# A change to a kernel

A Trainium2 kernel in raw Bass. Each change is traced through the code before it is run; then its result is given, and at the end why.

## The inputs

From the reference program:

~~~python
kernel_name = 'mk_seq_postln_d2_jaxref_r8_e5ca85'
~~~

The reference program's inputs, by name, type and shape:

~~~text
L0_attn_x: float32 [4, 512, 256]
L0_ffn_w_up_q: int32 [1024, 256]
L0_ffn_w_up_scale: float32 [1024, 4]
L0_ffn_b_up: float32 [1024]
L0_ffn_w_up_lora_a: float32 [256, 16]
L0_ffn_w_up_lora_b: float32 [16, 1024]
L0_ffn_w_down_q: int32 [256, 1024]
L0_ffn_w_down_scale: float32 [256, 16]
L0_ffn_b_down: float32 [256]
L0_ffn_w_down_lora_a: float32 [1024, 16]
L0_ffn_w_down_lora_b: float32 [16, 256]
L1_attn_W_key: float32 [64, 256]
L1_attn_W_value: float32 [64, 256]
L1_attn_W_output: float32 [256, 64]
L1_attn_W_shift: float32 [256, 256]
L1_attn_gate: float32 [256]
L1_attn_time_decay: float32 [64]
L1_attn_time_first: float32 [64]
L1_attn_ln_gamma: float32 [256]
L1_attn_ln_beta: float32 [256]
L1_ffn_gate_w: float32 [256, 8]
L1_ffn_w1: float32 [8, 256, 128]
L1_ffn_b1: float32 [8, 128]
L1_ffn_w2: float32 [8, 128, 256]
L1_ffn_b2: float32 [8, 256]
L1_ffn_shared_w1: float32 [256, 256]
L1_ffn_shared_b1: float32 [256]
L1_ffn_shared_w2: float32 [256, 256]
L1_ffn_shared_b2: float32 [256]
~~~

## The kernel

This version passes the check below. Parts that the changes do not touch are left out, as marked.

~~~python
from contextlib import ExitStack
import concourse.bass as bass
from concourse import mybir
F32 = mybir.dt.float32
F32R = mybir.dt.float32r
I32 = mybir.dt.int32
ALU = mybir.AluOpType
ACT = mybir.ActivationFunctionType
AX = mybir.AxisListType
P = 128
EPS = 1e-5
BLOCK = 64
RING = 3
FILLER = -3.0e38
TAKEN = 3.0e38
LN_SUMS, LN_STATS, LN_AGGR, LN_DONE = 2, 6, 10, 14
def post_ln_kernel(nc, x, up_q, up_scale, b_up, up_a, up_b, dn_q, dn_scale, b_down, dn_a, dn_b,
                   w_key, w_value, w_output, w_shift, gate, time_decay, time_first, ln_gamma,
                   ln_beta, gate_w, w1, b1, w2, b2, sw1, sb1, sw2, sb2, out):
    B, T, D = x.shape
    H = up_q.shape[0]
    R = up_a.shape[1]
    S = w_key.shape[0]
    E = gate_w.shape[1]
    DT, TT, HT = D // P, T // P, H // P
    SHT = sw1.shape[1] // P
    NU = E + SHT
    assert (D, T, S, E, w1.shape[2], B) == (256, 512, 64, 8, P, 4)
    with ExitStack() as ctx:
        def sb(name, shape, dt=F32):
            return ctx.enter_context(nc.sbuf_tensor(name, shape, dt))
        def pair(name, shape):
            return sb(name + "_hi", shape, F32R), sb(name + "_lo", shape, F32R)
        def sem(name):
            return ctx.enter_context(nc.semaphore(name))
        def f32(ap):
            return ap.bitcast(F32)
        bank = {n: ctx.enter_context(nc.psum_tensor(n, [P, 512], F32))
# ... lines 39 to 43 left out
        def tok(banks, t):
            return banks[t // 2][:, (t % 2) * D:(t % 2 + 1) * D]
# ... lines 46 to 51 left out
        gw_hl = pair("gate_w", [P, DT, E])
        w1_hl = pair("w1_w", [P, E, DT, P])
        w2_hl = pair("w2_w", [P, E, D])
        sw1_hl = pair("sw1_w", [P, DT, SHT * P])
        sw2_hl = pair("sw2_w", [P, SHT, D])
        b2_hl = pair("b2_rows", [P, D])
# ... lines 58 to 63 left out
        stage_q = sb("stage_q", [P, HT * D + DT * H])
        stage_lora = sb("stage_lora", [P, 3 * H])
        stage_sw = sb("stage_sw", [P, 2 * T])
        def view(buf, at, *shape):
            n = shape[0] * (shape[1] if len(shape) > 1 else 1) * (shape[2] if len(shape) > 2 else 1)
            ap = buf[:, at:at + n]
            if len(shape) == 2:
                return ap.rearrange("p (a b) -> p a b", a=shape[0])
            if len(shape) == 3:
                return ap.rearrange("p (a b c) -> p a b c", a=shape[0], b=shape[1])
            return ap
        w1r = view(stage_moe, 0, E, DT, P)
        w2r = view(stage_moe, E * D, E, D)
        GB = 4
# ... lines 78 to 96 left out
        sw1r = view(stage_sw, 0, DT, SHT * P)
        sw2r = view(stage_sw, T, SHT, D)
# ... lines 99 to 110 left out
        gwr = sb("gwr", [P, DT, E])
        b2r = sb("b2r", [P, D])
# ... lines 113 to 119 left out
        xin = sb("xin", [P, TT, D])
        x_hl = pair("x_or_x2T", [P, TT * D])
        x2T_hl = [p[:].rearrange("p (t n) -> p t n", t=DT) for p in x_hl]
        x_hl = [p[:].rearrange("p (t n) -> p t n", t=TT) for p in x_hl]
# ... lines 124 to 151 left out
        ld_x = sem("ld_x")
# ... lines 153 to 161 left out
        fold_v = sem("fold_v")
# ... lines 163 to 172 left out
        l1_hi = sem("l1_hi")
        l1_lo = sem("l1_lo")
        wsplit = sem("wsplit")
        t_ps = {n: sem(f"ps_{n}") for n in ("xT", "x1T", "x2T", "zT", "x3T")}
        t_hi = {n: sem(f"hi_{n}") for n in t_ps}
        t_lo = {n: sem(f"lo_{n}") for n in t_ps}
        ln = {n: sem(f"ln{n}") for n in range(1, 6)}
        ln_eps = {n: sem(f"ln_eps{n}") for n in range(1, 6)}
        ln_r = {n: sem(f"ln_rstd{n}") for n in range(1, 6)}
        x_parts = sem("x_parts")
        energy_ps = sem("energy_ps")
        soft_v = sem("soft_v")
        soft_e = sem("soft_e")
        PT_ps = sem("PT_ps")
        PT_hi = sem("PT_hi")
        PT_lo = sem("PT_lo")
        attn_ps = sem("attn_ps")
        res1 = sem("res1")
        hid_ps = sem("hid_ps")
# ... lines 192 to 196 left out
        shift_ps = sem("shift_ps")
# ... lines 198 to 207 left out
        g_bc = sem("g_bc")
        mhid_ps = sem("mhid_ps")
        mhid_r = sem("mhid_r")
        mhid_g = sem("mhid_g")
        mhid_hi = sem("mhid_hi")
        mhid_lo = sem("mhid_lo")
        moe_ps = sem("moe_ps")
        LN_OF = {1: (attn_ps, Mb), 2: (ffn_ps, Db), 3: (shift_ps, Mb), 4: (out_ps, Mb),
                 5: (moe_ps, Db)}
        N_GATE, N_SOFT, N_KV = 21, 5, 3
        L0 = [("x_split",), ("xT",), ("energy",), ("softmax",), ("PT",), ("attn",),
              ("ln_stats", 1), ("ln_apply", 1), ("x1T",)]
        L1 = [("x2T",), ("shift",), ("ln_stats", 3), ("ln_apply", 3), ("zT",), ("kv",), ("wkv",),
              ("outp",), ("ln_stats", 4), ("ln_apply", 4), ("x3T",), ("logits",), ("gating",),
              ("gT",)]
        def units(b, up, down, n, before=(), after=()):
            res = [(up, b, k) for k in range(LAG)] + list(before)
            for k in range(n):
                res += ([(up, b, k + LAG)] if k + LAG < n else []) + [(down, b, k)]
            return res
        LAG = 2
        def dense(m, f):
            res = []
            if m is not None:
                res = units(m, "eup", "edown", NU, before=[("gbias", m)])
            if f is not None:
                rest = units(f, "up", "down", HT)
                if m is not None:
                    res[-2:] = [rest[0], res[-2], rest[1], res[-1]]
                    rest = rest[LAG:]
            if m is not None:
                res += [("ln_stats", m, 5), ("ln_apply", m, 5)]
            if f is not None:
                res += rest + [("ln_stats", f, 2), ("ln_apply", f, 2)]
            return res
        def of(b, steps):
            return [(s[0], b, *s[1:]) for s in steps]
        def woven(main, side, at):
            res = []
            for i, s in enumerate(main):
                res.append(s)
                res += [side[n] for n, a in enumerate(at) if a == i]
            return res
        PLAN = {
            "start": [("x_split", 0), ("xT", 0), ("energy", 0), ("fold_up", 0), ("softmax", 0), ("PT", 0),
                      ("attn", 0), ("ln_stats", 0, 1), ("fold_down", 0), ("ln_apply", 0, 1), ("x1T", 0),
                      ("fold_l1", 0)],
            "first": [0, 1, 3, 4, 5, 7, 9, 11, 16],
            "second": [0, 1, 2, 3, 4, 5, 6, 7, 9, 10, 11, 12, 14, 17],
            "L0": [0, 1, 2, 4, 6, 8, 10, 11, 13],
            "L1": [14, 15, 17, 18, 20, 24, 25, 27, 30, 31, 33, 34, 36, 38],
            "last": [0, 1, 3, 4, 6, 7, 8, 10, 12, 13, 15, 16, 18, 20],
            "moe": 12,
        }
        PROLOGUE = PLAN["start"] + woven(dense(None, 0), of(1, L0), PLAN["first"])
        PROLOGUE.insert(len(PLAN["start"]) + PLAN["moe"], ("fold_moe", 0))
        PROLOGUE += woven(dense(None, 1), of(0, L1), PLAN["second"])
        def middle(i):
            return woven(dense(i - 1, i + 1), of(i + 1, L0) + of(i, L1), PLAN["L0"] + PLAN["L1"])
        LAST = woven(dense(B - 2, None), of(B - 1, L1), PLAN["last"]) + dense(B - 1, None)
        def slot(b):
            return 1 if isinstance(b, int) and b == B - 1 else 0
        def run(eng, ops):
            for s in PROLOGUE:
                if s[0] in ops:
                    ops[s[0]](*s[1:])
            for i in range(1, B - 1):
                for s in middle(i):
                    if s[0] in ops:
                        ops[s[0]](*s[1:])
            for s in LAST:
                if s[0] in ops:
                    ops[s[0]](*s[1:])
        block = ctx.enter_context(nc.Block())
        @block.sync
        def _(sp):
            def load_x(b):
                sp.dma_start(xin[:], x[b].rearrange("(t p) d -> p t d", p=P)).then_inc(ld_x, 16)
            load_x(0)
            sp.dma_start(upq, up_q.rearrange("(k p) d -> p k d", p=P)).then_inc(ld_up, 16)
            sp.dma_start(ups[:], up_scale.rearrange("(k p) c -> p k c", p=P)).then_inc(ld_up, 16)
            sp.wait_ge(zeroed, 1)
            sp.dma_start(upa[:, :, 0:R], up_a.rearrange("(t p) r -> p t r", p=P)).then_inc(ld_up, 16)
            sp.dma_start(upb[0:R, :], up_b).then_inc(ld_up, 16)
            sp.dma_start(bup_c[:], b_up.rearrange("(k p) -> p k", p=P),
                         allow_slow_non_contiguous=True).then_inc(ld_up, 16)
            sp.dma_start(dnq, dn_q.rearrange("(t p) h -> p t h", p=P)).then_inc(ld_dn, 16)
            sp.dma_start(dns[:], dn_scale.rearrange("(t p) c -> p t c", p=P)).then_inc(ld_dn, 16)
            sp.dma_start(dna[:, :, 0:R], dn_a.rearrange("(k p) r -> p k r", p=P)).then_inc(ld_dn, 16)
            sp.dma_start(dnb[0:R, :], dn_b).then_inc(ld_dn, 16)
            sp.dma_start(w1r, w1.rearrange("e (t p) h -> p e t h", p=P)).then_inc(ld_moe, 16)
            sp.dma_start(w2r, w2.rearrange("e p d -> p e d")).then_inc(ld_moe, 16)
            sp.dma_start(sw1r, sw1.rearrange("(t p) h -> p t h", p=P)).then_inc(ld_moe, 16)
            sp.dma_start(sw2r, sw2.rearrange("(t p) d -> p t d", p=P)).then_inc(ld_moe, 16)
            sp.dma_start(b2r[1:1 + E, :], b2).then_inc(ld_moe, 16)
            sp.dma_start(b2r[1 + E:1 + 2 * E, :], b2).then_inc(ld_moe, 16)
            sp.dma_start(b2r[1 + 2 * E:2 + 2 * E, :], sb2.rearrange("(a d) -> a d", a=1)).then_inc(ld_moe, 16)
            sp.dma_start(b1_c[:, 0:E], b1.rearrange("e p -> p e"),
                         allow_slow_non_contiguous=True).then_inc(ld_moe, 16)
            sp.dma_start(b1_c[:, E:NU], sb1.rearrange("(k p) -> p k", p=P),
                         allow_slow_non_contiguous=True).then_inc(ld_moe, 16)
            sp.dma_start(gwr[:], gate_w.rearrange("(t p) e -> p t e", p=P)).then_inc(ld_moe, 16)
            sp.wait_ge(ln[1], LN_SUMS)
            load_x(1)
            def save(b):
                sp.wait_ge(ln[5], b * LN_DONE + LN_DONE)
                sp.dma_start(out[b].rearrange("(t p) d -> p t d", p=P), obuf[:]).then_inc(saved, 16)
            for i in range(1, B - 1):
                sp.wait_ge(ln[1], i * LN_DONE + LN_SUMS)
                sp.dma_start(xin[:], x.rearrange("b (t p) d -> b p t d", p=P)[bass.ds(i + 1, 1)].rearrange("a p t d -> (a p) t d")).then_inc(ld_x, 16)
                sp.wait_ge(ln[5], (i - 1) * LN_DONE + LN_DONE)
                sp.dma_start(out.rearrange("b (t p) d -> b p t d", p=P)[bass.ds(i - 1, 1)].rearrange("a p t d -> (a p) t d"), obuf[:]).then_inc(saved, 16)
            for b in (B - 2, B - 1):
                save(b)
            sp.wait_ge(saved, 16 * (B + 1))
        @block.gpsimd
        def _(pool):
            g = nc.gpsimd
            g.memset(ident[:], 0.0).then_inc(id_ready, 1)
            pool.wait_ge(id_ready, 1)
            g.affine_select(out=ident[:], in_=ident[:], compare_op=ALU.not_equal, fill=1.0, base=0,
                            pattern=[[-1, P]], channel_multiplier=1).then_inc(id_ready, 1)
            for zero in (upa, upb, dna, dnb, b2r[:]):
                op = g.memset(zero, 0.0)
            op.then_inc(zeroed, 1)
            g.memset(mhalf[:], -0.5).then_inc(const_ready, 1)
            g.memset(logit[:], FILLER).then_inc(const_ready, 1)
            def x_split(b):
                pool.wait_ge(ld_x, b * 16 + 16)
                if not (isinstance(b, int) and b < 2):
                    pool.wait_ge(shift_ps, (b - 2) * 2 + 2)
                g.tensor_copy(x_hl[0][:], xin[:]).then_inc(x_parts, 1)
                pool.wait_ge(x_parts, b * 2 + 1)
                g.tensor_tensor(x_hl[1][:], xin[:], f32(x_hl[0][:]), ALU.subtract).then_inc(x_parts, 1)
            def ln_stats(b, n):
                if n == 1:
                    pool.wait_ge(const_ready, 3)
                pool.wait_ge(ln[n], b * LN_DONE + LN_AGGR)
                g.tensor_scalar(veps[:], mv[n][:, :, 1], EPS, None, ALU.add).then_inc(ln_eps[n], 1)
                pool.wait_ge(ln_eps[n], b + 1)
                g.tensor_tensor(rstd[n][:], veps[:], mhalf[:], ALU.pow).then_inc(ln_r[n], 1)
            def bias_row(b):
                pool.wait_ge(ld_bc, 16 * 5)
                if isinstance(b, int) and b == 0:
                    pool.wait_ge(dn_lo, 4)
                else:
                    pool.wait_ge(ln[2], (b - 1) * LN_DONE + LN_SUMS)
                pool.wait_ge(ln[1], b * LN_DONE + LN_DONE)
                for t in range(TT):
                    op = g.tensor_tensor(x1res[:, t, :], x1[:, t, :], bdown_bc[:], ALU.add)
                    op.then_inc(res1, 1)
            def keep_row(b):
                pool.wait_ge(fold_a, 3)
                pool.wait_ge(fold_v, 8)
                pool.wait_ge(ln[2], b * LN_DONE + LN_DONE)
                for t in range(TT):
                    g.tensor_tensor(x2keep[:, t, :], x2[:, t, :], keep_bc[:], ALU.mult).then_inc(keep2, 1)
            def fold_moe(_):
                pool.wait_ge(ld_moe, 16 * 10)
                parts = [(gw_hl, gwr), (b2_hl, b2r), (w1_hl, w1r), (w2_hl, w2r), (sw1_hl, sw1r),
                         (sw2_hl, sw2r)]
                for n, (hl, raw) in enumerate(parts):
                    g.tensor_copy(hl[0][:], raw[:]).then_inc(wsplit, 1)
                    pool.wait_ge(wsplit, 2 * n + 1)
                    g.tensor_tensor(hl[1][:], raw[:], f32(hl[0][:]), ALU.subtract).then_inc(wsplit, 1)
            def fold_l1(_):
                pool.wait_ge(l1_ps, 2)
                g.memset(gA[:], 0.0).then_inc(const_ready, 1)
                pool.wait_ge(const_ready, 4)
                g.memset(gA[:, :, 1 + 2 * E:2 + 2 * E], 1.0).then_inc(const_ready, 1)
                g.memset(gB[:], 0.0).then_inc(const_ready, 1)
            def gT(b):
                pool.wait_ge(gT_sb, b * 3 + 1)
                for e in range(GB):
                    g.drain()
                    g.partition_broadcast(gbc[:, e, :], gAT[32 * e:32 * e + 1, :],
                                          channels=P).then_inc(g_bc, 1)
                g.drain()
            def eup(b, k):
                if k + GB < E:
                    pool.wait_ge(gT_sb, b * 3 + 2)
                    pool.wait_ge(mhid_g, b * E + k + 1)
                    g.drain()
                    g.partition_broadcast(gbc[:, k, :], gBT[32 * k:32 * k + 1, :],
                                          channels=P).then_inc(g_bc, 1)
                    g.drain()
            def ln_apply(b, n):
                if n == 1:
                    bias_row(b)
                if n == 2:
                    keep_row(b)
            run(pool, {"x_split": x_split, "ln_stats": ln_stats, "ln_apply": ln_apply, "gT": gT,
                       "eup": eup, "fold_moe": fold_moe, "fold_l1": fold_l1})
        @block.scalar
        def _(act):
            a = nc.scalar
            for dst, src in ((bdown_bc, b_down), (gate_bc, gate), (gamma_bc, ln_gamma),
                             (beta_bc, ln_beta)):
                act.dma_start(dst[:], src.rearrange("(a d) -> a d", a=1).to_broadcast((P, D))).then_inc(ld_bc, 16)
            act.dma_start(gate_c[:, 0:DT], gate.rearrange("(t p) -> p t", p=P),
                          allow_slow_non_contiguous=True).then_inc(ld_bc, 16)
            act.dma_start(shr[:], w_shift.rearrange("(t p) d -> p t d", p=P)).then_inc(ld_l1, 16)
            act.dma_start(kvr[0:S, :], w_value).then_inc(ld_l1, 16)
            act.dma_start(kvr[S:2 * S, :], w_key).then_inc(ld_l1, 16)
            act.dma_start(wor[:, :, 0:S], w_output.rearrange("(t p) s -> p t s", p=P)).then_inc(ld_l1, 16)
            act.dma_start(wor[:, :, S:2 * S], w_output.rearrange("(t p) s -> p t s", p=P)).then_inc(ld_l1, 16)
            act.dma_start(tdec[0:S, 0:1], time_decay.rearrange("(s a) -> s a", a=1)).then_inc(ld_l1, 16)
            act.dma_start(tdec[S:2 * S, 0:1], time_first.rearrange("(s a) -> s a", a=1)).then_inc(ld_l1, 16)
            def turned(name, hl, b):
                for t in range(DT):
                    act.wait_ge(t_ps[name], b * DT + t + 1)
                    a.activation(hl[0][:, t, :], Tb[t][:], ACT.Copy).then_inc(t_hi[name], 1)
            def softmax(b):
                act.wait_ge(soft_v, b * N_SOFT + 2)
                for i in range(DT):
                    a.activation(prob[:, i, :], Mb[0][:, i * D:(i + 1) * D], ACT.Exp, bias=nmx[:, i:i + 1],
                                 accum_out=esum[:, i:i + 1]).then_inc(soft_e, 1)
            def PT(b):
                act.wait_ge(PT_ps, b + 1)
                a.activation(PT_hl[0][:].rearrange("p t d -> p (t d)"), Mb[1][:], ACT.Copy).then_inc(PT_hi, 1)
            def fold_up(_):
                act.wait_ge(lora_t, 1)
                a.activation(upaT[:], Db[1][:, 0:D], ACT.Copy).then_inc(lora_sb, 1)
                for i in range(2):
                    act.wait_ge(lora_t, 2 + i)
                    a.activation(dnaT[:, i * 512:(i + 1) * 512], Ub[i][:], ACT.Copy).then_inc(lora_sb, 1)
                for n in range(4):
                    act.wait_ge(up_ps, n + 1)
                    a.activation(up_hl[0][:, n // 2, (n % 2) * 512:(n % 2 + 1) * 512], (Db + Ub)[n][:],
                                 ACT.Copy).then_inc(up_hi, 1)
            def fold_down(_):
                for n in range(4):
                    act.wait_ge(dn_ps, n + 1)
                    a.activation(dn_hl[0][:, 2 * n:2 * n + 2, :].rearrange("p k d -> p (k d)"),
                                 (Db + Ub)[n][:], ACT.Copy).then_inc(dn_hi, 1)
                act.wait_ge(ld_bc, 16 * 5)
                a.activation(gate_bc[:], gate_bc[:], ACT.Tanh, scale=0.5).then_inc(fold_a, 1)
                a.activation(gate_c[:, DT:2 * DT], gate_c[:, 0:DT], ACT.Tanh, scale=0.5).then_inc(fold_a, 1)
                act.wait_ge(ld_l1, 16 * 7)
                a.activation(tdec[:, 1:2], tdec[:, 0:1], ACT.Exp).then_inc(fold_a, 1)
            def fold_l1(_):
                act.wait_ge(l1_ps, 1)
                a.activation(sh_hl[0][:].rearrange("p t d -> p (t d)"), Mb[0][:], ACT.Copy).then_inc(l1_hi, 1)
                act.wait_ge(l1_ps, 2)
                a.activation(kv_hl[0][:].rearrange("p t d -> p (t d)"), Mb[1][:, 0:D], ACT.Copy).then_inc(l1_hi, 1)
                a.activation(wo_hl[0][:], Mb[1][:, D:2 * D], ACT.Copy).then_inc(l1_hi, 1)
            def up(b, k):
                act.wait_ge(hid_ps, b * HT + k + 1)
                a.activation(rbuf[(NU + k) % RING], Ub[k % 2][:], ACT.Relu, bias=bup_c[:, k:k + 1]).then_inc(hid_r, 1)
                act.wait_ge(hid_r, b * HT + k + 1)
                a.activation(r_hi[(NU + k) % RING][:], rbuf[(NU + k) % RING], ACT.Copy).then_inc(hid_hi, 1)
            def kv(b):
                act.wait_ge(kv_ps, b + 1)
                a.activation(tanh_k[S:2 * S, :], Mb[0][S:2 * S, :], ACT.Tanh, bias=kvc[S:2 * S, 1:2],
                             scale=0.5).then_inc(kv_act, 1)
                act.wait_ge(kv_act, b * 2 + 1)
                a.activation(ex_k[0:S, :], tanh_k[S:2 * S, :], ACT.Exp, bias=kvc[S:2 * S, 2:3],
                             scale=kvc[S:2 * S, 2:3]).then_inc(kv_act, 1)
            def states_hi(b):
                act.wait_ge(kv_v, b * N_KV + 2)
                a.activation(st_hl[0:S, :], states[0:S, :], ACT.Copy).then_inc(st_hi, 1)
            def gating(b):
                act.wait_ge(gate_v, b * N_GATE + 11)
                a.activation(gexp[:], gexp[:], ACT.Exp).then_inc(gate_e, 1)
            def gT(b):
                act.wait_ge(gT_ps, b * 2 + 1)
                a.activation(gAT, Tb[0][:], ACT.Copy).then_inc(gT_sb, 1)
                act.wait_ge(gT_ps, b * 2 + 2)
                a.activation(gBT, Tb[1][:], ACT.Copy).then_inc(gT_sb, 1)
                a.activation(gAT_r[:], Tb[0][:], ACT.Copy).then_inc(gT_sb, 1)
            def eup(b, k):
                r = k % RING
                act.wait_ge(mhid_ps, b * NU + k + 1)
                a.activation(rbuf[r], Ub[k % 2][:], ACT.Gelu, bias=b1_c[:, k:k + 1]).then_inc(mhid_r, 1)
                if k < E:
                    act.wait_ge(mhid_g, b * E + k + 1)
                else:
                    act.wait_ge(mhid_r, b * NU + k + 1)
                a.activation(r_hi[r][:], rbuf[r], ACT.Copy).then_inc(mhid_hi, 1)
            run(act, {
                "xT": lambda b: turned("xT", xT_hl, b), "x1T": lambda b: turned("x1T", x1T_hl, b),
                "x2T": lambda b: turned("x2T", x2T_hl, b), "zT": lambda b: turned("zT", zT_hl, b),
                "x3T": lambda b: turned("x3T", x3T_hl[slot(b)], b), "softmax": softmax, "PT": PT,
                "fold_up": fold_up, "fold_down": fold_down, "fold_l1": fold_l1, "up": up, "kv": kv,
                "wkv": states_hi, "gating": gating, "gT": gT, "eup": eup})
        @block.vector
        def _(dve):
            v = nc.vector
            v.memset(pad[:], 0.0).then_inc(saved, 16)
            v.memset(decay[:], 1.0).then_inc(const_ready, 1)
            def turned(name, hl, b):
                for t in range(DT):
                    dve.wait_ge(t_hi[name], b * DT + t + 1)
                    v.tensor_tensor(hl[1][:, t, :], Tb[t][:], f32(hl[0][:, t, :]), ALU.subtract).then_inc(t_lo[name], 1)
            def ln_stats(b, n):
                ready, banks = LN_OF[n]
                y = {1: x1, 2: x2, 3: z, 4: x3[slot(b)], 5: obuf}[n]
                res = {1: xin, 2: x1res, 3: x2keep, 4: x2, 5: x3[slot(b)]}[n]
                base = b * LN_DONE
                if n == 2:
                    dve.wait_ge(res1, b * TT + TT)
                if n == 3:
                    dve.wait_ge(keep2, b * TT + TT)
                if n == 5:
                    dve.wait_ge(saved, b * 16 + 16)
                for i in range(2):
                    dve.wait_ge(ready, b * 2 + i + 1)
                    v.tensor_tensor(y[:, 2 * i:2 * i + 2, :].rearrange("p t d -> p (t d)"), banks[i][:],
                                    res[:, 2 * i:2 * i + 2, :].rearrange("p t d -> p (t d)"),
                                    ALU.add).then_inc(ln[n], 1)
                for t in range(TT):
                    dve.wait_ge(ln[n], base + t // 2 + 1)
                    v.bn_stats(stats[:, t, :], y[:, t, :]).then_inc(ln[n], 1)
                for t in range(TT):
                    dve.wait_ge(ln[n], base + LN_SUMS + TT)
                    v.bn_aggr(mv[n][:, t, :], stats[:, t, :]).then_inc(ln[n], 1)
            def ln_apply(b, n):
                dst = {1: x1, 2: x2, 3: z, 4: x3[slot(b)], 5: obuf}[n]
                dve.wait_ge(ln_r[n], b + 1)
                for t in range(TT):
                    v.tensor_scalar(dst[:, t, :], dst[:, t, :], mv[n][:, t, 0:1], rstd[n][:, t:t + 1],
                                    ALU.subtract, ALU.mult).then_inc(ln[n], 1)
            def softmax(b):
                base = b * N_SOFT
                dve.wait_ge(energy_ps, b + 1)
                v.tensor_reduce(mx[:], Mb[0][:].rearrange("p (i j) -> p i j", i=DT), AX.X, ALU.max).then_inc(soft_v, 1)
                dve.wait_ge(soft_v, base + 1)
                v.tensor_scalar(nmx[:], mx[:], -1.0, None, ALU.mult).then_inc(soft_v, 1)
                dve.wait_ge(soft_e, b * DT + DT)
                v.reciprocal(erec[:], esum[:]).then_inc(soft_v, 1)
                dve.wait_ge(soft_v, base + 3)
                for i in range(DT):
                    v.tensor_scalar(prob[:, i, :], prob[:, i, :], erec[:, i:i + 1], None, ALU.mult).then_inc(soft_v, 1)
            def PT(b):
                dve.wait_ge(PT_hi, b + 1)
                v.tensor_tensor(PT_hl[1][:].rearrange("p t d -> p (t d)"), Mb[1][:],
                                f32(PT_hl[0][:]).rearrange("p t d -> p (t d)"), ALU.subtract).then_inc(PT_lo, 1)
            def dequant(dst, q, scale, n):
                v.scalar_tensor_tensor(
                    out=dst.rearrange("p k (c j) -> p (k c) j", j=BLOCK),
                    in0=q.rearrange("p k (c j) -> p (k c) j", j=BLOCK), scalar=-7.5,
                    in1=scale[:].rearrange("p k (c a) -> p (k c) a", a=1).to_broadcast((P, n, BLOCK)),
                    op0=ALU.add, op1=ALU.mult).then_inc(fold_v, 1)
            def fold_up(_):
                dve.wait_ge(ld_up, 16 * 5)
                dequant(wq, upq, ups, HT * D // BLOCK)
                for n in range(4):
                    dst = (slice(None), n // 2, slice((n % 2) * 512, (n % 2 + 1) * 512))
                    dve.wait_ge(up_hi, n + 1)
                    v.tensor_tensor(up_hl[1][dst], (Db + Ub)[n][:], f32(up_hl[0][dst]), ALU.subtract).then_inc(up_lo, 1)
            def fold_down(_):
                dve.wait_ge(ld_dn, 16 * 4)
                dequant(wqd, dnq, dns, DT * H // BLOCK)
                for n in range(4):
                    dve.wait_ge(dn_hi, n + 1)
                    v.tensor_tensor(dn_hl[1][:, 2 * n:2 * n + 2, :].rearrange("p k d -> p (k d)"), (Db + Ub)[n][:],
                                    f32(dn_hl[0][:, 2 * n:2 * n + 2, :]).rearrange("p k d -> p (k d)"),
                                    ALU.subtract).then_inc(dn_lo, 1)
                dve.wait_ge(fold_a, 2)
                v.tensor_scalar(gate_c[:, 0:DT], gate_c[:, DT:2 * DT], 0.5, 0.5, ALU.mult, ALU.add).then_inc(fold_v, 1)
                v.tensor_scalar(keep_bc[:], gate_bc[:], -0.5, 0.5, ALU.mult, ALU.add).then_inc(fold_v, 1)
                dve.wait_ge(ld_l1, 16 * 7)
                dve.wait_ge(fold_v, 4)
                for t in range(DT):
                    v.tensor_scalar(shr[:, t, :], shr[:, t, :], gate_c[:, t:t + 1], None, ALU.mult).then_inc(fold_v, 1)
                v.tensor_tensor(kvb, kvr[:], beta_bc[:], ALU.mult).then_inc(fold_v, 1)
                v.tensor_tensor(kvr[:], kvr[:], gamma_bc[:], ALU.mult).then_inc(fold_v, 1)
                dve.wait_ge(fold_v, 8)
                v.tensor_reduce(kvc[:, 0:1], kvb, AX.X, ALU.add).then_inc(fold_v, 1)
                dve.wait_ge(fold_v, 9)
                v.tensor_scalar(kvc[:, 1:2], kvc[:, 0:1], 0.5, None, ALU.mult).then_inc(fold_v, 1)
                dve.wait_ge(fold_a, 3)
                v.tensor_scalar(kvc[:, 2:3], tdec[:, 1:2], -0.5, None, ALU.mult).then_inc(fold_v, 1)
                dve.wait_ge(const_ready, 3)
                v.tensor_scalar(decay[0:S, :], decay[0:S, :], tdec[0:S, 1:2], None, ALU.mult).then_inc(fold_v, 1)
            def fold_l1(_):
                dve.wait_ge(l1_hi, 1)
                v.tensor_tensor(sh_hl[1][:].rearrange("p t d -> p (t d)"), Mb[0][:],
                                f32(sh_hl[0][:]).rearrange("p t d -> p (t d)"), ALU.subtract).then_inc(l1_lo, 1)
                dve.wait_ge(l1_hi, 3)
                v.tensor_tensor(kv_hl[1][:].rearrange("p t d -> p (t d)"), Mb[1][:, 0:D],
                                f32(kv_hl[0][:]).rearrange("p t d -> p (t d)"), ALU.subtract).then_inc(l1_lo, 1)
                v.tensor_tensor(wo_hl[1][:], Mb[1][:, D:2 * D], f32(wo_hl[0][:]), ALU.subtract).then_inc(l1_lo, 1)
            def up(b, k):
                dve.wait_ge(hid_hi, b * HT + k + 1)
                r = (NU + k) % RING
                v.tensor_tensor(r_lo[r][:], rbuf[r], f32(r_hi[r][:]), ALU.subtract).then_inc(hid_lo, 1)
            def recur(b):
                dve.wait_ge(kv_act, b * 2 + 2)
                if isinstance(b, int) and b == 0 or True:
                    dve.wait_ge(fold_v, 12)
                v.scalar_tensor_tensor(out=wkv[0:S, :], in0=Mb[0][0:S, :], scalar=kvc[0:S, 0:1],
                                       in1=ex_k[0:S, :], op0=ALU.add, op1=ALU.mult).then_inc(kv_v, 1)
                dve.wait_ge(kv_v, b * N_KV + 1)
                v.tensor_tensor_scan(states[0:S, :], decay[0:S, :], wkv[0:S, :], 0.0, ALU.mult, ALU.add).then_inc(kv_v, 1)
                dve.wait_ge(st_hi, b + 1)
                v.tensor_tensor(st_hl[S:2 * S, :], states[0:S, :], f32(st_hl[0:S, :]), ALU.subtract).then_inc(kv_v, 1)
            def gating(b):
                base, n = b * N_GATE, [0]
                def step(op):
                    op.then_inc(gate_v, 1)
                    n[0] += 1
                def settle():
                    dve.wait_ge(gate_v, base + n[0])
# ... lines 612 to 643 left out
            def eup(b, k):
                r = k % RING
                if k < E:
                    dve.wait_ge(mhid_r, b * NU + k + 1)
                    dve.wait_ge(g_bc, b * E + k + 1)
                    v.tensor_tensor(rbuf[r], rbuf[r], gbc[:, k % GB, :], ALU.mult).then_inc(mhid_g, 1)
                dve.wait_ge(mhid_hi, b * NU + k + 1)
                v.tensor_tensor(r_lo[r][:], rbuf[r], f32(r_hi[r][:]), ALU.subtract).then_inc(mhid_lo, 1)
            run(dve, {
                "xT": lambda b: turned("xT", xT_hl, b), "x1T": lambda b: turned("x1T", x1T_hl, b),
                "x2T": lambda b: turned("x2T", x2T_hl, b), "zT": lambda b: turned("zT", zT_hl, b),
                "x3T": lambda b: turned("x3T", x3T_hl[slot(b)], b), "softmax": softmax, "PT": PT,
                "ln_stats": ln_stats, "ln_apply": ln_apply, "fold_up": fold_up, "fold_down": fold_down,
                "fold_l1": fold_l1, "up": up, "wkv": recur, "gating": gating, "eup": eup})
        @block.tensor
        def _(pe):
            mm = nc.tensor.matmul
            def three(dst, w_hl, m_hl, cols, rows, first, last):
                for i, (w, m) in enumerate(((0, 0), (0, 1), (1, 0))):
                    op = mm(dst, w_hl[w][cols], m_hl[m][rows], start=first and i == 0,
                            stop=last and i == 2, skip_group_check=True)
                return op
            def turn(src, name, after, b, count):
                for t in range(DT):
                    for c in range(TT):
                        if t == 0:
                            pe.wait_ge(after, b * count + count - TT + c + 1)
                        op = nc.tensor.transpose(Tb[t][:, c * P:(c + 1) * P], src[:, c, t * P:(t + 1) * P], ident[:])
                    op.then_inc(t_ps[name], 1)
            def xT(b):
                pe.wait_ge(id_ready, 2)
                pe.wait_ge(ld_x, b * 16 + 16)
                if not (isinstance(b, int) and b < 2):
                    pe.wait_ge(gT_sb, (b - 2) * 3 + 3)
                for t in range(DT):
                    for c in range(TT):
                        op = nc.tensor.transpose(Tb[t][:, c * P:(c + 1) * P], xin[:, c, t * P:(t + 1) * P], ident[:])
                    op.then_inc(t_ps["xT"], 1)
            def energy(b):
                pe.wait_ge(x_parts, b * 2 + 2)
                for i in range(DT):
                    for c in range(TT):
                        op = three(Mb[0][:, i * D:(i + 1) * D], x_hl, x_hl, (slice(None), c, slice(i * P, (i + 1) * P)),
                                   (slice(None), c, slice(None)), c == 0, c == TT - 1)
                op.then_inc(energy_ps, 1)
            def PT(b):
                pe.wait_ge(soft_v, b * N_SOFT + 5)
                for j in range(DT):
                    for i in range(DT):
                        op = nc.tensor.transpose(Mb[1][:, j * D + i * P:j * D + (i + 1) * P],
                                                 prob[:, i, j * P:(j + 1) * P], ident[:])
                op.then_inc(PT_ps, 1)
            def attn(b):
                pe.wait_ge(PT_lo, b + 1)
                pe.wait_ge(t_lo["xT"], b * DT + DT)
                for c in range(TT):
                    for j in range(DT):
                        op = three(tok(Mb, c), xT_hl, PT_hl, (slice(None), j, slice(c * P, (c + 1) * P)),
                                   (slice(None), j, slice(None)), j == 0, j == DT - 1)
                    if c % 2:
                        op.then_inc(attn_ps, 1)
            def fold_up(_):
                pe.wait_ge(ld_up, 16 * 5)
                for t in range(DT):
# ... lines 708 to 714 left out
                pe.wait_ge(lora_sb, 3)
                pe.wait_ge(fold_v, 1)
                for n in range(4):
                    t, half = n // 2, n % 2
# ... lines 719 to 724 left out
                    op.then_inc(up_ps, 1)
            def fold_down(_):
                pe.wait_ge(fold_v, 2)
                for n in range(4):
                    pe.wait_ge(up_lo, n + 1)
# ... lines 730 to 738 left out
                    op.then_inc(dn_ps, 1)
            def fold_l1(_):
                pe.wait_ge(ln[1], LN_SUMS)
                pe.wait_ge(fold_v, 8)
                for t in range(DT):
                    for e in range(DT):
                        op = nc.tensor.transpose(Mb[0][:, t * D + e * P:t * D + (e + 1) * P],
                                                 shr[:, e, t * P:(t + 1) * P], ident[:])
                op.then_inc(l1_ps, 1)
                for t in range(DT):
                    nc.tensor.transpose(Mb[1][:, t * P:(t + 1) * P], kvr[:, t * P:(t + 1) * P], ident[:])
                for t in range(DT):
                    op = nc.tensor.transpose(Mb[1][:, D + t * P:D + (t + 1) * P], wor[:, t, :], ident[:])
                op.then_inc(l1_ps, 1)
            def x1T(b):
                turn(x1, "x1T", ln[1], b, LN_DONE)
            def up(b, k):
                if k == 0:
                    pe.wait_ge(dn_lo, 4)
                    pe.wait_ge(t_lo["x1T"], b * DT + DT)
                if k >= 2:
                    pe.wait_ge(hid_r, b * HT + k - 1)
                elif not (isinstance(b, int) and b < 2):
                    pe.wait_ge(mhid_r, (b - 2) * NU + NU - 1 + k)
                for t in range(DT):
                    op = three(Ub[k % 2][:], up_hl, x1T_hl, (slice(None), t, slice(k * P, (k + 1) * P)),
                               (slice(None), t, slice(None)), t == 0, t == DT - 1)
                op.then_inc(hid_ps, 1)
            def down_of(k, r, hl, first, last):
                for c in range(TT):
                    op = three(tok(Db, c), (r_hi[r], r_lo[r]), hl, (slice(None), slice(c * P, (c + 1) * P)),
                               (slice(None), k if hl is not sw2_hl else k - E, slice(None)), first and c % 2 == 0, last)
                    if last and c % 2:
                        op.then_inc(moe_ps if hl is not dn_hl else ffn_ps, 1)
            def down(b, k):
                pe.wait_ge(hid_lo, b * HT + k + 1)
                if k == 0 and not (isinstance(b, int) and b < 2):
                    pe.wait_ge(ln[5], (b - 2) * LN_DONE + LN_SUMS)
                down_of(k, (NU + k) % RING, dn_hl, k == 0, k == HT - 1)
            def x2T(b):
                if not (isinstance(b, int) and b == B - 1):
                    pe.wait_ge(t_lo["x1T"], (b + 1) * DT + DT)
                else:
                    pe.wait_ge(gT_sb, (b - 1) * 3 + 3)
                turn(x2, "x2T", ln[2], b, LN_DONE)
            def shift(b):
                pe.wait_ge(l1_lo, 3)
                pe.wait_ge(t_lo["x2T"], b * DT + DT)
                for c in range(TT):
                    s = (c + TT // 2) % TT
                    for t in range(DT):
                        op = three(tok(Mb, c), x2T_hl, sh_hl, (slice(None), t, slice(s * P, (s + 1) * P)),
                                   (slice(None), t, slice(None)), t == 0, t == DT - 1)
                    if c % 2:
                        op.then_inc(shift_ps, 1)
            def zT(b):
                turn(z, "zT", ln[3], b, LN_DONE)
            def kv(b):
                pe.wait_ge(t_lo["zT"], b * DT + DT)
                for t in range(DT):
                    op = three(Mb[0][:], kv_hl, zT_hl, (slice(None), t, slice(None)), (slice(None), t, slice(None)),
                               t == 0, t == DT - 1)
                op.then_inc(kv_ps, 1)
            def outp(b):
                pe.wait_ge(kv_v, b * N_KV + 3)
                for c in range(TT):
                    for n in range(2):
                        op = mm(tok(Mb, c), st_hl[:, c * P:(c + 1) * P], wo_hl[n][:], start=n == 0, stop=n == 1,
                                skip_group_check=True)
                    if c % 2:
                        op.then_inc(out_ps, 1)
            def x3T(b):
                turn(x3[slot(b)], "x3T", ln[4], b, LN_DONE)
            def logits(b):
                pe.wait_ge(wsplit, 12)
                pe.wait_ge(t_lo["x3T"], b * DT + DT)
                for c in range(TT):
                    for t in range(DT):
                        op = three(Mb[1][:, c * E:(c + 1) * E], x3T_hl[slot(b)], gw_hl,
                                   (slice(None), t, slice(c * P, (c + 1) * P)), (slice(None), t, slice(None)),
                                   t == 0, t == DT - 1)
                op.then_inc(logit_ps, 1)
            def gT(b):
                pe.wait_ge(gate_v, b * N_GATE + N_GATE)
                for n, src in enumerate((gA, gB)):
                    for c in range(TT):
                        op = nc.tensor.transpose(Tb[n][:, c * P:(c + 1) * P], src[:, c, :], ident[:])
                    op.then_inc(gT_ps, 1)
            def eup(b, k):
                if k == 0:
                    pe.wait_ge(wsplit, 12)
                if k >= 2:
                    pe.wait_ge(mhid_r, b * NU + k - 1)
                elif not (isinstance(b, int) and b == B - 1):
                    pe.wait_ge(hid_r, (b + 1) * HT + HT - 1 + k)
                w, cols = (w1_hl, (slice(None), k)) if k < E else (sw1_hl, (slice(None),))
                for t in range(DT):
                    at = (*cols, t, slice(None)) if k < E else (slice(None), t, slice((k - E) * P, (k - E + 1) * P))
                    op = three(Ub[k % 2][:], w, x3T_hl[slot(b)], at, (slice(None), t, slice(None)), t == 0, t == DT - 1)
                op.then_inc(mhid_ps, 1)
            def gbias(b):
                pe.wait_ge(gT_sb, b * 3 + 3)
                pe.wait_ge(ln[2], (b + 1) * LN_DONE + LN_SUMS) if not (isinstance(b, int) and b == B - 1) else \
                    pe.wait_ge(ln[5], (b - 1) * LN_DONE + LN_SUMS)
                for c in range(TT):
                    for n in range(2):
                        mm(tok(Db, c), gAT_r[:, c * P:(c + 1) * P], b2_hl[n][:], start=n == 0 and c % 2 == 0, stop=False,
                           skip_group_check=True)
            def edown(b, k):
                pe.wait_ge(mhid_lo, b * NU + k + 1)
                down_of(k, k % RING, w2_hl if k < E else sw2_hl, False, k == NU - 1)
# ... lines 850 to 853 left out
_INS = ["L0_attn_x", "L0_ffn_w_up_q", "L0_ffn_w_up_scale", "L0_ffn_b_up", "L0_ffn_w_up_lora_a",
# ... lines 855 to 860 left out
def kernel(**inputs):
# ... lines 862 to 866 left out
    for name in _INS:
        a = np.ascontiguousarray(inputs[name])
        arrays[f"in_{name}"] = a
        args.append(nc.dram_tensor(f"in_{name}", a.shape, mybir.dt.from_np(a.dtype), kind="ExternalInput").ap())
    shape = inputs["L0_attn_x"].shape
    args.append(nc.dram_tensor("out_x", shape, F32, kind="ExternalOutput").ap())
# ... lines 873 to 876 left out
~~~

## The check

Each version is built for the chip and then run in the instruction-level simulator with its race detector on. The run must end, and the outputs must be finite and agree with the reference within bounds. A version can fail by a data race, a semaphore race, a deadlock, NaN or inf, wrong values, a read of memory that it has not written, or a refusal by the build. The simulator fills memory that was never written with NaN and refuses most reads of bytes that still belong to an earlier tile.

## Change 1, to the kernel above

~~~diff
--- before.py
+++ after.py
@@ -13,6 +13,16 @@
 RING = 3
 FILLER = -3.0e38
 TAKEN = 3.0e38
+PLAN = {
+    "start": [("x_split", 0), ("xT", 0), ("energy", 0), ("fold_up", 0), ("softmax", 0), ("PT", 0),
+              ("attn", 0), ("ln_stats", 0, 1), ("fold_down", 0), ("ln_apply", 0, 1), ("x1T", 0),
+              ("fold_l1", 0)],
+    "first": [0, 1, 3, 4, 5, 7, 9, 11, 16] + [2, 4, 8, 10, 12, 15],
+    "second": [0, 1, 2, 3, 4, 5, 6, 7, 9, 10, 11, 12, 14, 17],
+    "L0": [0, 1, 2, 4, 6, 8, 10, 11, 13],
+    "L1": [14, 15, 17, 18, 20, 24, 25, 27, 30, 31, 33, 34, 36, 38],
+    "last": [0, 1, 3, 4, 6, 7, 8, 10, 12, 13, 15, 16, 18, 20],
+}
 LN_SUMS, LN_STATS, LN_AGGR, LN_DONE = 2, 6, 10, 14
 def post_ln_kernel(nc, x, up_q, up_scale, b_up, up_a, up_b, dn_q, dn_scale, b_down, dn_a, dn_b,
                    w_key, w_value, w_output, w_shift, gate, time_decay, time_first, ln_gamma,
@@ -179,6 +189,7 @@
         ln = {n: sem(f"ln{n}") for n in range(1, 6)}
         ln_eps = {n: sem(f"ln_eps{n}") for n in range(1, 6)}
         ln_r = {n: sem(f"ln_rstd{n}") for n in range(1, 6)}
+        x_hi = sem("x_hi")
         x_parts = sem("x_parts")
         energy_ps = sem("energy_ps")
         soft_v = sem("soft_v")
@@ -214,7 +225,9 @@
         moe_ps = sem("moe_ps")
         LN_OF = {1: (attn_ps, Mb), 2: (ffn_ps, Db), 3: (shift_ps, Mb), 4: (out_ps, Mb),
                  5: (moe_ps, Db)}
+        N_SPLIT = 2 * (4 + E)
         N_GATE, N_SOFT, N_KV = 21, 5, 3
+        FOLD_MOE = [("fold_moe", n, 6) for n in range(6)]
         L0 = [("x_split",), ("xT",), ("energy",), ("softmax",), ("PT",), ("attn",),
               ("ln_stats", 1), ("ln_apply", 1), ("x1T",)]
         L1 = [("x2T",), ("shift",), ("ln_stats", 3), ("ln_apply", 3), ("zT",), ("kv",), ("wkv",),
@@ -248,20 +261,8 @@
                 res.append(s)
                 res += [side[n] for n, a in enumerate(at) if a == i]
             return res
-        PLAN = {
-            "start": [("x_split", 0), ("xT", 0), ("energy", 0), ("fold_up", 0), ("softmax", 0), ("PT", 0),
-                      ("attn", 0), ("ln_stats", 0, 1), ("fold_down", 0), ("ln_apply", 0, 1), ("x1T", 0),
-                      ("fold_l1", 0)],
-            "first": [0, 1, 3, 4, 5, 7, 9, 11, 16],
-            "second": [0, 1, 2, 3, 4, 5, 6, 7, 9, 10, 11, 12, 14, 17],
-            "L0": [0, 1, 2, 4, 6, 8, 10, 11, 13],
-            "L1": [14, 15, 17, 18, 20, 24, 25, 27, 30, 31, 33, 34, 36, 38],
-            "last": [0, 1, 3, 4, 6, 7, 8, 10, 12, 13, 15, 16, 18, 20],
-            "moe": 12,
-        }
-        PROLOGUE = PLAN["start"] + woven(dense(None, 0), of(1, L0), PLAN["first"])
-        PROLOGUE.insert(len(PLAN["start"]) + PLAN["moe"], ("fold_moe", 0))
-        PROLOGUE += woven(dense(None, 1), of(0, L1), PLAN["second"])
+        PROLOGUE = (PLAN["start"] + woven(dense(None, 0), of(1, L0) + FOLD_MOE[:6], PLAN["first"])
+                    + woven(dense(None, 1), of(0, L1), PLAN["second"]))
         def middle(i):
             return woven(dense(i - 1, i + 1), of(i + 1, L0) + of(i, L1), PLAN["L0"] + PLAN["L1"])
         LAST = woven(dense(B - 2, None), of(B - 1, L1), PLAN["last"]) + dense(B - 1, None)
@@ -332,13 +333,6 @@
             op.then_inc(zeroed, 1)
             g.memset(mhalf[:], -0.5).then_inc(const_ready, 1)
             g.memset(logit[:], FILLER).then_inc(const_ready, 1)
-            def x_split(b):
-                pool.wait_ge(ld_x, b * 16 + 16)
-                if not (isinstance(b, int) and b < 2):
-                    pool.wait_ge(shift_ps, (b - 2) * 2 + 2)
-                g.tensor_copy(x_hl[0][:], xin[:]).then_inc(x_parts, 1)
-                pool.wait_ge(x_parts, b * 2 + 1)
-                g.tensor_tensor(x_hl[1][:], xin[:], f32(x_hl[0][:]), ALU.subtract).then_inc(x_parts, 1)
             def ln_stats(b, n):
                 if n == 1:
                     pool.wait_ge(const_ready, 3)
@@ -362,14 +356,23 @@
                 pool.wait_ge(ln[2], b * LN_DONE + LN_DONE)
                 for t in range(TT):
                     g.tensor_tensor(x2keep[:, t, :], x2[:, t, :], keep_bc[:], ALU.mult).then_inc(keep2, 1)
-            def fold_moe(_):
+            small = [(gw_hl, gwr, slice(None)), (b2_hl, b2r, slice(None)), (sw1_hl, sw1r, slice(None)),
+                     (sw2_hl, sw2r, slice(None))]
+            parts = small + [(hl, raw, slice(e, e + 2)) for e in range(0, E, 2) for hl, raw in
+                             ((w1_hl, w1r), (w2_hl, w2r))]
+            def fold_moe(piece, pieces):
                 pool.wait_ge(ld_moe, 16 * 10)
-                parts = [(gw_hl, gwr), (b2_hl, b2r), (w1_hl, w1r), (w2_hl, w2r), (sw1_hl, sw1r),
-                         (sw2_hl, sw2r)]
-                for n, (hl, raw) in enumerate(parts):
-                    g.tensor_copy(hl[0][:], raw[:]).then_inc(wsplit, 1)
+                for n in range(len(parts) * piece // pieces, len(parts) * (piece + 1) // pieces):
+                    hl, raw, e = parts[n]
+                    if raw is gwr or raw is b2r:
+                        raw = raw[:]
+                    if n < len(small):
+                        hi, lo = hl[0][:], hl[1][:]
+                    else:
+                        hi, lo, raw = hl[0][:, e], hl[1][:, e], raw[:, e]
+                    g.tensor_copy(hi, raw).then_inc(wsplit, 1)
                     pool.wait_ge(wsplit, 2 * n + 1)
-                    g.tensor_tensor(hl[1][:], raw[:], f32(hl[0][:]), ALU.subtract).then_inc(wsplit, 1)
+                    g.tensor_tensor(lo, raw, f32(hi), ALU.subtract).then_inc(wsplit, 1)
             def fold_l1(_):
                 pool.wait_ge(l1_ps, 2)
                 g.memset(gA[:], 0.0).then_inc(const_ready, 1)
@@ -396,7 +399,7 @@
                     bias_row(b)
                 if n == 2:
                     keep_row(b)
-            run(pool, {"x_split": x_split, "ln_stats": ln_stats, "ln_apply": ln_apply, "gT": gT,
+            run(pool, {"ln_stats": ln_stats, "ln_apply": ln_apply, "gT": gT,
                        "eup": eup, "fold_moe": fold_moe, "fold_l1": fold_l1})
         @block.scalar
         def _(act):
@@ -413,6 +416,13 @@
             act.dma_start(wor[:, :, S:2 * S], w_output.rearrange("(t p) s -> p t s", p=P)).then_inc(ld_l1, 16)
             act.dma_start(tdec[0:S, 0:1], time_decay.rearrange("(s a) -> s a", a=1)).then_inc(ld_l1, 16)
             act.dma_start(tdec[S:2 * S, 0:1], time_first.rearrange("(s a) -> s a", a=1)).then_inc(ld_l1, 16)
+            def x_split(b):
+                act.wait_ge(ld_x, b * 16 + 16)
+                if not (isinstance(b, int) and b < 2):
+                    act.wait_ge(shift_ps, (b - 2) * 2 + 2)
+                for i in range(2):
+                    half = slice(2 * i, 2 * i + 2)
+                    a.activation(x_hl[0][:, half, :], xin[:, half, :], ACT.Copy).then_inc(x_hi, 1)
             def turned(name, hl, b):
                 for t in range(DT):
                     act.wait_ge(t_ps[name], b * DT + t + 1)
@@ -485,6 +495,7 @@
                     act.wait_ge(mhid_r, b * NU + k + 1)
                 a.activation(r_hi[r][:], rbuf[r], ACT.Copy).then_inc(mhid_hi, 1)
             run(act, {
+                "x_split": x_split,
                 "xT": lambda b: turned("xT", xT_hl, b), "x1T": lambda b: turned("x1T", x1T_hl, b),
                 "x2T": lambda b: turned("x2T", x2T_hl, b), "zT": lambda b: turned("zT", zT_hl, b),
                 "x3T": lambda b: turned("x3T", x3T_hl[slot(b)], b), "softmax": softmax, "PT": PT,
@@ -495,6 +506,12 @@
             v = nc.vector
             v.memset(pad[:], 0.0).then_inc(saved, 16)
             v.memset(decay[:], 1.0).then_inc(const_ready, 1)
+            def x_split(b):
+                for i in range(2):
+                    half = slice(2 * i, 2 * i + 2)
+                    dve.wait_ge(x_hi, b * 2 + i + 1)
+                    v.tensor_tensor(x_hl[1][:, half, :], xin[:, half, :], f32(x_hl[0][:, half, :]),
+                                    ALU.subtract).then_inc(x_parts, 1)
             def turned(name, hl, b):
                 for t in range(DT):
                     dve.wait_ge(t_hi[name], b * DT + t + 1)
@@ -650,6 +667,7 @@
                 dve.wait_ge(mhid_hi, b * NU + k + 1)
                 v.tensor_tensor(r_lo[r][:], rbuf[r], f32(r_hi[r][:]), ALU.subtract).then_inc(mhid_lo, 1)
             run(dve, {
+                "x_split": x_split,
                 "xT": lambda b: turned("xT", xT_hl, b), "x1T": lambda b: turned("x1T", x1T_hl, b),
                 "x2T": lambda b: turned("x2T", x2T_hl, b), "zT": lambda b: turned("zT", zT_hl, b),
                 "x3T": lambda b: turned("x3T", x3T_hl[slot(b)], b), "softmax": softmax, "PT": PT,
@@ -680,9 +698,10 @@
                         op = nc.tensor.transpose(Tb[t][:, c * P:(c + 1) * P], xin[:, c, t * P:(t + 1) * P], ident[:])
                     op.then_inc(t_ps["xT"], 1)
             def energy(b):
-                pe.wait_ge(x_parts, b * 2 + 2)
                 for i in range(DT):
                     for c in range(TT):
+                        if i == 0 and c % 2 == 0:
+                            pe.wait_ge(x_parts, b * 2 + c // 2 + 1)
                         op = three(Mb[0][:, i * D:(i + 1) * D], x_hl, x_hl, (slice(None), c, slice(i * P, (i + 1) * P)),
                                    (slice(None), c, slice(None)), c == 0, c == TT - 1)
                 op.then_inc(energy_ps, 1)
@@ -810,7 +829,7 @@
             def x3T(b):
                 turn(x3[slot(b)], "x3T", ln[4], b, LN_DONE)
             def logits(b):
-                pe.wait_ge(wsplit, 12)
+                pe.wait_ge(wsplit, N_SPLIT)
                 pe.wait_ge(t_lo["x3T"], b * DT + DT)
                 for c in range(TT):
                     for t in range(DT):
@@ -826,7 +845,7 @@
                     op.then_inc(gT_ps, 1)
             def eup(b, k):
                 if k == 0:
-                    pe.wait_ge(wsplit, 12)
+                    pe.wait_ge(wsplit, N_SPLIT)
                 if k >= 2:
                     pe.wait_ge(mhid_r, b * NU + k - 1)
                 elif not (isinstance(b, int) and b == B - 1):
~~~

### Trace

1. The diff, hunk by hunk.
 - `PLAN` moves to module scope; `"moe"` goes; `"first"` gains `[2, 4, 8, 10, 12, 15]`.
 - A semaphore `x_hi` is added.
 - `N_SPLIT = 2 * (4 + E)` and `FOLD_MOE` (six tuples) are added.
 - `PROLOGUE` weaves the six pieces instead of inserting one `fold_moe`.
 - Pool loses `x_split`; Pool `fold_moe(piece, pieces)` works on slices of the weights and increments `wsplit`.
 - ACT gains an `x_split` writing `x_hl[0]` in halves; DVE gains one writing `x_hl[1]` and incrementing `x_parts`.
 - The three `run` tables change to match.
 - PE `energy` waits per half; `logits` and `eup` wait for `N_SPLIT`.

2. Plan arithmetic. `of(1, L0)` has 9 steps and `FOLD_MOE` 6, so 15 sides meet 9 + 6 = 15 positions. H is 1024, since `dn_hl` is filled by four writes of two k each, so HT = 8. `dense(None, 0)` has 16 up/down steps plus two ln steps, indices 0 to 17; the largest position is 16. Every side is emitted once. The tuple `("fold_moe", n, 6)` becomes `fold_moe(n, 6)`, which fits the new signature. `"moe"` is not read in any printed line.

3. Does the `wsplit` count agree? `parts` holds 4 small entries and 4 x 2 slices, 12 in all; `12*piece//6` gives parts 0-1, 2-3, ..., 10-11. Each part increments twice: 24 = `N_SPLIT` = 2*(4+8). The inner wait `2 * n + 1` uses the global n: n = 0 waits 1, n = 5 waits 11 after ten earlier increments plus the copy, n = 11 waits 23. Only Pool increments it. Counts agree.

4. Shapes and legality of the slices. For w1, `hl[0][:, e]` and `raw[:, e]` are both [128, 2, 2, 128]; for w2, both [128, 2, 256]. e = 0, 2, 4, 6 covers all eight experts. `gwr` and `b2r` are tensors and get `[:]`; `sw1r` and `sw2r` are already access patterns made by `view`. All operands are SBUF, so Pool may touch them. `f32(hi)` bitcasts a pattern, as elsewhere.

5. New `x_split` operands. ACT copies `xin[:, half, :]`, fp32, into an F32R half of `x_hl[0]`, the form `turned` uses. DVE subtracts two SBUF operands, both starting at partition 0, so the Trainium skill's VectorE hang over different start quadrants cannot arise. Halves 0:2 and 2:4 cover TT = 4. Apart from ACT's read of `xin`, no operand is new to its engine.

6. Does `energy` read a half too soon? ACT half i raises `x_hi` to 2b+i+1; DVE waits that value, writes the lo half, and raises `x_parts` to 2b+i+1. PE for i = 0 waits 2b+1 at c = 0 and 2b+2 at c = 2. For b = 0 that is 1 and 2; for b = 2, 5 and 6; for b = 3, 7 and 8. c = 0, 1 read the first half only; c = 2, 3 the second; i = 1 comes after both. The hi half is covered because DVE passed `x_hi` first. Each semaphore has one incrementing engine, so no wait can be met by a different increment. Matmul order and `start` flags are unchanged.

7. Can ACT overwrite `x_hl` while it is still read? For b = 1 ACT waits `ld_x` 32; the load waited for `ln[1] >= 2`, which follows `attn_ps`, hence softmax, `energy_ps` and `energy(0)`. For b = 2 it waits `shift_ps >= 2`, for b = 3 `>= 4`: the shift that last read `x2T_hl` in the same bytes. The DVE write inherits that through `x_hi`. The opposite direction: `x2T(b)` on PE waits `t_lo["x1T"]` of b+1, after `energy(b+1)`. Both directions hold.

8. Can the next load overwrite `xin` under the new readers? `load_x(1)` waits `ln[1] >= 2`. ACT's read leads to `x_hi`, DVE's to `x_parts`, then energy, softmax, PT, attn and the sums. Later loads wait `i*14 + 2` with the same chain. DVE's residual read of `xin` is itself the increment. Closed.

9. Mb[0] before `energy(1)`: fold_l1 has ACT and DVE reading it. `energy` sits after main index 3, `down(0, 0)`, which waits `hid_lo >= 1`, made by DVE after its fold_l1. The Trainium skill states that ScalarE and VectorE queues are strict FIFO. `x_parts >= 3` now also comes from that same DVE queue. For b >= 2 the last Mb[0] reader is `ln_stats(.., 4)`, and PE's `x3T` already waited on `ln[4]`.

10. Does moving the work to ACT and DVE make a cycle? Start: ACT waits `ld_x` 16, DVE waits `x_hi`, and PE `xT(0)` needs neither engine's `x_split`. First: ACT does `up(0,0)`, then waits `ld_x` 32, already released. Middle i = 1: after `eup(0,0)` ACT waits `ld_x` 48, whose load waits `ln[1] >= 16`, reached in the prologue, and `shift_ps >= 2` from "second". Middle i = 2: the load of x[3] sits behind the save of 0, `ln[5] >= 14`, reached in middle(1). None depends on later ACT work.

11. Pool order in "first": pieces 0, 1, 2 at 2, 4, 8; `ln_stats(1,1)` at 9; piece 3 at 10; `bias_row(1)` at 11 waits `ln[2] >= 2`, made by DVE at index 16. Pieces 4 and 5 then follow. Does DVE reach index 16 without them? It needs `ln_r[1] >= 2` (Pool, index 9), `res1 >= 4` (start) and `ffn_ps`; neither piece 4 nor piece 5. The consumers, `logits` and `eup`, come later. No cycle.

12. Staging reuse. `w1r` and `w2r` lie in `stage_moe`, and the buffers placed over it are on left-out lines. Pieces 3 to 5 now follow `ln_stats(1,1)`, so DVE's first write of `x2` at 16 is no longer behind them. `x2keep`, `z`, the kv buffers and `gbc` are behind them: `keep_row(0)` at 17 waits `ln[2] >= 14`, which DVE raises only after Pool's `ln_r[2]` of `ln_stats(0,2)`, issued after piece 5, and its `keep2` gates `ln_stats(0,3)`. Only an overlay of `x2` on `stage_moe` would race, and no printed line shows one.

13. Weighing. Counts, shapes, halves and waits agree; the printed lines show no fault. The riskiest access is ACT's write of `x_hl[0]` over `x2T_hl`, closed by `act.wait_ge(shift_ps, (b - 2) * 2 + 2)`. The remainder is the unseen overlay of step 12, a possible race. The forecast is a pass.

Verdict before the run: it passes the check (chance of passing: 86 in 100).

### Result

The version failed with a data race.

~~~text
RaceCondition: Single-core race (core 0)
WRITE(stage_q) without proper synchronization with prior op READ(stage_q) which is Pool instruction #17, but this WRITE is only synchronized with Pool instructions through #16.
Prior Instruction I-110 :  PL TensorTensor wait:S[ln1]>=14 out=[dt.float32@stage_q_set+2048:[[4096, 128], [1, 256]]] in=[dt.float32@stage_q_set+1024:[[4096, 128], [1, 256]], dt.float32@bdown_bc_set:[[256, 128], [1, 256]]] op=AluOpType.add  update:S[res1]++1
Current Instruction I-1035 : DVE TensorTensor wait:S[attn_ps]>=3 out=[dt.float32@stage_q_set+1024:[[4096, 128], [1, 512]]] in=[dt.float32@M0_set:[[512, 128], [1, 512]], dt.float32@xin_set:[[1024, 128], [1, 512]]] op=AluOpType.add  update:S[ln1]++1
~~~

## Trying a fix

The current instruction is DVE's first sum of `ln_stats(1, 1)`: it waits `attn_ps` >= 3 and writes `x1` at `stage_q`+1024. The prior one, Pool #17, is the t = 0 add of `bias_row(0)`, which reads that place and raises `res1`; DVE knows Pool only through #16. Before the change Pool's `x_split(1)` followed `bias_row(0)` in its queue, so `x_parts` carried those reads through `energy(1)`, softmax and attn to DVE. Moving `x_split` to ACT and DVE cut that path. `ln_stats(0, 2)` waits `res1` >= 4, but at main index 16, while `ln_stats(1, 1)` stands at 9. The write needs `res1` >= b * TT, here 4. Waiting in DVE's `ln_stats` orders exactly the writer and keeps Pool free of the split. Batches 2 and 3 are already covered by the earlier `ln_stats(b - 1, 2)`.

~~~diff
--- before.py
+++ after.py
@@ -522,4 +522,6 @@
                 res = {1: xin, 2: x1res, 3: x2keep, 4: x2, 5: x3[slot(b)]}[n]
                 base = b * LN_DONE
+                if n == 1 and not (isinstance(b, int) and b == 0):
+                    dve.wait_ge(res1, b * TT)
                 if n == 2:
                     dve.wait_ge(res1, b * TT + TT)
~~~

All four adds of `bias_row(b - 1)` finish before `x1` is rewritten. No cycle arises: `bias_row(0)` needs `ld_bc`, `dn_lo` and `ln[1]` >= 14, all due earlier. The next `res1` increments wait for `ln[1]` >= b * 14 + 14, after this wait. Pool's `gA` memsets remain ordered by `wsplit` >= 24. The remaining risk is another ordering that Pool's `x_split` carried for an overlay on a left-out line, which this race may have hidden. Chance of passing: 85 in 100.

The patched version passed the check.

The run confirms that the missing order was `res1`: with it the outputs agree and no second race shows; the patched version was not run on a chip. The patch cures the fault and keeps `x_split` on ACT and DVE. It adds slightly more order than the first half needs, since that sum overwrites only tiles 0 and 1 yet waits for all four adds. A wait per half, `(b - 1) * TT + 2 * i + 2`, would do too, but was not run.

## Why change 1 failed

The Trainium skill's architecture page states that engines run in parallel and synchronize only through semaphores. A buffer rewritten by one engine therefore needs a wait, direct or through a chain of waits, that covers the last reads of it by another. The passing kernel had only such a chain: no wait before this write named the reads themselves. A chip could likewise overwrite `x1` before a late Pool reads it; not run.

The trace in hindsight. No step asked what else Pool's `x_split` had ordered. Step 1 records "Pool loses `x_split`"; steps 6 to 9 then follow only `x_hl` and `xin`, the operands of the moved instructions, and Mb[0], the bank that `energy` writes. It was assumed that a moved block orders nothing but its own data.

Step 11 came closest: it lists "`res1 >= 4` (start)" as needed at DVE index 16 and puts `ln_stats(1,1)` at 9, but tests only for a cycle. The printed `y = {1: x1, ...}`, the read in `bias_row` and those two positions show the write before the wait.

Step 12 looked for reuse of staging space by `x2` and concluded that only such an overlay "would race"; step 13 added "the printed lines show no fault". Both are false: `x1` is reused under its own name, so no left-out layout was needed. The patched version leaves the order of `x2` and the fold pieces as it was, and its run shows no such race. Of the deciding steps, 3 and 6 hold.

To carry over. When a block moves off an engine, list the engine's earlier reads and writes that later engines learned of only through that block's semaphore, and find another wait, or chain of waits, for each later access that conflicts with one of them.
